# A change to a kernel

A Trainium2 kernel in raw Bass. Each change is traced through the code before it is run; then its result is given, and at the end why.

## The inputs

The reference program's inputs, by name, type and shape:

~~~text
x: float32 [16, 256, 128]
ctx_1024: float32 [16, 64, 128]
L0_xattn_Wq: float32 [128, 128]
L0_xattn_bq: float32 [128]
L0_xattn_Wk: float32 [128, 128]
L0_xattn_bk: float32 [128]
L0_xattn_Wv: float32 [128, 128]
L0_xattn_bv: float32 [128]
L0_xattn_Wo: float32 [128, 128]
L0_xattn_bo: float32 [128]
L0_ffn_Wr: float32 [128, 8]
L0_ffn_br: float32 [8]
L0_ffn_W1: float32 [8, 128, 512]
L0_ffn_b1: float32 [8, 512]
L0_ffn_W2: float32 [8, 512, 128]
L0_ffn_b2: float32 [8, 128]
~~~

## The kernel

This version passes the check below.

~~~python
import numpy as np
import concourse.bass as bass
from concourse import mybir
from contextlib import ExitStack
F32 = mybir.dt.float32
F32R = mybir.dt.float32r
U32 = mybir.dt.uint32
ALU = mybir.AluOpType
ACT = mybir.ActivationFunctionType
AX_X = mybir.AxisListType.X
P = 128
HEADS = 16
SLOTS = 4
EPS = 1e-5
_WIDTHS = [("ident", P), ("wq_t", P), ("wk_t", P), ("wr", 8), ("bq_col", 1), ("bk_col", 1), ("head_mask", SLOTS),
           ("half_mask", 2), ("max_rows", 2), ("v_fill", 32), ("wv_t", P), ("wo_t", P),
           ("bv_rep", P), ("bo_row", P), ("br_row", 8)]
COL = {}
_at = 0
for _name, _w in _WIDTHS:
    COL[_name] = (_at, _at + _w)
    _at += _w
CONST_W = _at
FIRST_W = COL["wv_t"][0]
def xattn_moe_kernel(nc, x, ctx_t, consts, experts, out):
    B, TOK, D = x.shape
    KEYS = ctx_t.shape[2]
    QT = TOK // P
    HD = D // HEADS
    FC = 4
    F = FC * P
    NE = experts.shape[0]
    HALF = P // 2
    GROUPS = 4
    PAIRS = HEADS // 2
    SCALE = 1.0 / float(np.sqrt(np.float32(HD)))
    assert D == P and QT == 2 and 2 * KEYS == P and HD == 8 and SLOTS == 4 and B == 16
    with ExitStack() as ctx:
        def sb(name, shape, dt=F32):
            return ctx.enter_context(nc.sbuf_tensor(name, shape, dt))
        def psum(name):
            return ctx.enter_context(nc.psum_tensor(name, [P, 2, TOK], F32))
        def sem(name):
            return ctx.enter_context(nc.semaphore(name))
        QB = 3
        cst = sb("cst", [P, CONST_W])
        ctx_sb = sb("ctx_sb", [P, B, KEYS])
        x_sb = sb("x_sb", [P, B, QT, D])
        minus_half = sb("minus_half", [P, QT])
        minus_one = sb("minus_one", [P, QT])
        eps_sb = sb("eps_sb", [P, QT])
        zeros = sb("zeros", [P, TOK])
        table_in = sb("table_in", [P, QT])
        stats1 = sb("stats1", [P, 2, QT, 6])
        mv1 = sb("mv1", [P, B, QT, 2])
        rstd1 = sb("rstd1", [P, B, QT, 1])
        ve1 = sb("ve1", [P, B, QT, 1])
        nm1 = sb("nm1", [P, B, QT, 1])
        shift1 = sb("shift1", [P, B, QT, 1])
        stats2 = sb("stats2", [P, 2, QT, 6])
        mv2 = sb("mv2", [P, 2, QT, 2])
        rstd2 = sb("rstd2", [P, 2, QT, 1])
        ve2 = sb("ve2", [P, 2, QT, 1])
        xn1 = sb("xn1", [P, B, QT, D])
        xn1_t = sb("xn1_t", [P, TOK])
        q_parts = sb("q_parts", [P, 2, 2, TOK], F32R)
        q_stack = sb("q_stack", [P, QB, SLOTS, TOK], F32R)
        k_parts = sb("k_parts", [P, 2, B * KEYS], F32R)
        k_stack = sb("k_stack", [P, SLOTS, B * KEYS])
        k_all = sb("k_all", [P, SLOTS, B * KEYS], F32R)
        k_diag = sb("k_diag", [P, SLOTS, B, 2, KEYS], F32R)
        v_all = sb("v_all", [P, B, PAIRS, 2 * HD, 2])
        negmax = sb("negmax", [P, 2, QT, HEADS])
        negmax_t = sb("negmax_t", [HEADS, 2, TOK], F32R)
        probs_t = sb("probs_t", [P, PAIRS, TOK])
        heads_sb = sb("heads_sb", [P, 2, TOK])
        numer = sb("numer", [P, 2, TOK])
        denom = sb("denom", [P, 2, TOK])
        inv_sum = sb("inv_sum", [P, TOK])
        attn_t = sb("attn_t", [P, TOK])
        bo_all = sb("bo_all", [P, D])
        x_bo = sb("x_bo", [P, 2, QT, D])
        x1 = sb("x1", [P, 3, QT, D])
        x1_b2 = sb("x1_b2", [P, QT, D])
        xn2 = sb("xn2", [P, 2, QT, D])
        xn2_t = sb("xn2_t", [P, 2, TOK])
        tok_sum = sb("tok_sum", [P, 2])
        route = sb("route", [1, NE])
        route_top = sb("route_top", [1, 8])
        expert_id = sb("expert_id", [1, 2, 8], U32)
        EW = F + FC + F + D
        ew = sb("ew", [P, 2, EW])
        hid_t = sb("hid_t", [P, FC, TOK])
        y_sb = sb("y_sb", [P, 2, QT, D])
        bank_a, bank_b, bank_c, bank_d, bank_e, bank_f, bank_g, bank_q = [psum(f"bank_{k}") for k in "abcdefgq"]
        MAX_BANK = [bank_a, bank_b, bank_c, bank_d]
        SCORE_BANK = [bank_e, bank_f, bank_a, bank_b]
        UP_BANK = [bank_c, bank_d]
        def const(name):
            a, b = COL[name]
            return cst[:, a:b]
        def const_col(name, k):
            a = COL[name][0] + k
            return cst[:, a:a + 1]
        def b1_of(par, c):
            return ew[:, par, F + c:F + c + 1]
        def w2_of(par, c):
            return ew[:, par, F + FC + c * D:F + FC + (c + 1) * D]
        def b2_of(par):
            return ew[:, par, F + FC + F:EW]
        def flat(bank):
            return bank.rearrange("p a t -> p (a t)")
        XLOADS = [0, 1, 2, 4, 10, B]
        PIECE = 4
        CLOADS = [0, 4, 8, B]
        STATS_AT = {-3: (0,), -2: (1,), 0: (2, 3), 1: (4, 5), 2: (6, 7), **{t: (t + 5,) for t in range(3, B - 5)}}
        SCALE_AT = {-3: ((0, 1),), -2: ((1, 2),), 0: ((2, 3),), 1: ((3, 4),), 2: ((4, 6),), 3: ((6, 8),),
                    **{t: ((t + 4, t + 5),) for t in range(4, B - 4)}}
        XN_AT = {1: (3,), 2: (4,), 3: (5,), 4: (6, 7), **{t: (t + 3,) for t in range(5, B - 3)}}
        LATE = 1
        ENDING = 2
        VLATE = 4
        FILLERS = {0: 2, 1: 2, 2: 2, 3: 2, 4: 2}
        RAMP = 5
        def late(n):
            return n < LATE
        def ending(n):
            return n >= ENDING
        ON_DVE = 2
        x_in = [sem(f"x_in{k}") for k in range(len(XLOADS) - 1)]
        cst_in = [sem(f"cst_in{k}") for k in range(2)]
        ctx_in = [sem(f"ctx_in{k}") for k in range(len(CLOADS) - 1)]
        kstack_in = [sem(f"kstack_in{k}") for k in range(3)]
        qstack_in = [sem(f"qstack_in{k}") for k in range(QB)]
        max_in = [sem(f"max_in{k}") for k in range(QB)]
        up_in = [sem(f"up_in{k}") for k in range(2)]
        down_in = [sem(f"down_in{k}") for k in range(2)]
        y_out = [sem(f"y_out{k}") for k in range(2)]
        numer_in = sem("numer_in")
        denom_in = sem("denom_in")
        qzero_done = sem("qzero_done")
        qzero_pool = sem("qzero_pool")
        klo_done = sem("klo_done")
        kall_dve = sem("kall_dve")
        kzero_dve = sem("kzero_dve")
        xn1_dve = sem("xn1_dve")
        bo_done = sem("bo_done")
        st1_raw = sem("st1_raw")
        st1_done = sem("st1_done")
        max_done = sem("max_done")
        qlo_done = sem("qlo_done")
        inv_done = sem("inv_done")
        x1_done = sem("x1_done")
        st2_raw = sem("st2_raw")
        st2_done = sem("st2_done")
        route_done = sem("route_done")
        top_done = sem("top_done")
        id_done = sem("id_done")
        y_done = sem("y_done")
        khi_done = sem("khi_done")
        kall_act = sem("kall_act")
        v_act = sem("v_act")
        xn1_act = sem("xn1_act")
        xn1t_done = sem("xn1t_done")
        qhi_done = sem("qhi_done")
        maxt_done = sem("maxt_done")
        hid_done = sem("hid_done")
        exp_done = sem("exp_done")
        heads_out = sem("heads_out")
        xn2t_done = sem("xn2t_done")
        k_proj = sem("k_proj")
        v_proj = sem("v_proj")
        bv_proj = sem("bv_proj")
        tr1_done = sem("tr1_done")
        q_proj = sem("q_proj")
        smax_done = sem("smax_done")
        tmax_done = sem("tmax_done")
        s_done = sem("s_done")
        pv_done = sem("pv_done")
        o_proj = sem("o_proj")
        tr2_done = sem("tr2_done")
        logit_done = sem("logit_done")
        up_done = sem("up_done")
        down_done = sem("down_done")
        zeros_set = sem("zeros_set")
        half_set = sem("half_set")
        kzero_pool = sem("kzero_pool")
        nm1_done = sem("nm1_done")
        shift1_done = sem("shift1_done")
        kdiag_done = sem("kdiag_done")
        vfill_done = sem("vfill_done")
        ve1_done = sem("ve1_done")
        rstd1_done = sem("rstd1_done")
        ve2_done = sem("ve2_done")
        rstd2_done = sem("rstd2_done")
        xn2_done = sem("xn2_done")
        attn_done = sem("attn_done")
        xbo_done = sem("xbo_done")
        x1b2_done = sem("x1b2_done")
        STEPS = range(-3, B + 6)
        def maxt_bank(n):
            return bank_d if n < RAMP else bank_f
        def live(n):
            return 0 <= n < B
        KGROUPS = [(0, PIECE), (PIECE, 2 * PIECE), (2 * PIECE, B)]
        def k_bank(g):
            return flat(bank_f) if g == 2 else bank_g[:, 1, :]
        def k_cols(g):
            return slice(KGROUPS[g][0] * KEYS, KGROUPS[g][1] * KEYS)
        def v_bank(c):
            return bank_g[:, c // 3, :]
        def cols_of(c):
            return slice(c * PIECE * KEYS, (c + 1) * PIECE * KEYS)
        block = ctx.enter_context(nc.Block())
        @block.sync
        def _(sp):
            def load_x(k):
                a, b = XLOADS[k], XLOADS[k + 1]
                sp.dma_start(x_sb[:, a:b], x[a:b].rearrange("b (p q) d -> p b q d", q=QT)).then_inc(x_in[k], 16)
            load_x(0)
            sp.dma_start(ctx_sb[:, 0:CLOADS[1]], ctx_t[0:CLOADS[1]].rearrange("b p k -> p b k")).then_inc(ctx_in[0], 16)
            load_x(1)
            load_x(2)
            def stack_k(g):
                cols = k_cols(g)
                if g == 0:
                    sp.wait_ge(kzero_dve, 1)
                else:
                    sp.wait_ge(kzero_pool, 1)
                sp.wait_ge(khi_done, g + 1)
                for row in range(2):
                    sp.dma_start(k_stack[row::4, :, cols], k_parts[:, 0, cols].bitcast(F32)
                                 ).then_inc(kstack_in[g], 16)
                sp.wait_ge(klo_done, g + 1)
                sp.dma_start(k_stack[2::4, :, cols], k_parts[:, 1, cols].bitcast(F32)).then_inc(kstack_in[g], 16)
            def stack_q_high(n):
                buf = n % QB
                sp.wait_ge(qhi_done, n + 1)
                if n <= 1:
                    sp.wait_ge(qzero_done, n + 1)
                if n == 2:
                    sp.wait_ge(qzero_pool, 1)
                if n >= QB:
                    sp.wait_ge(s_done, GROUPS * (n - QB + 1))
                for row in (0, 2):
                    sp.dma_start(q_stack[row::4, buf].bitcast(F32), q_parts[:, n % 2, 0, :].bitcast(F32)
                                 ).then_inc(qstack_in[buf], 16)
            def stack_q_low(n):
                buf = n % QB
                sp.wait_ge(qlo_done, n + 1)
                sp.dma_start(q_stack[1::4, buf].bitcast(F32), q_parts[:, n % 2, 1, :].bitcast(F32)
                             ).then_inc(qstack_in[buf], 16)
            def stack_max(n):
                buf = n % QB
                sp.wait_ge(maxt_done, n + 1)
                if n >= QB:
                    sp.wait_ge(s_done, GROUPS * (n - QB + 1))
                sp.dma_start(q_stack[3::32, buf].bitcast(F32), negmax_t[:, n % 2, :].bitcast(F32)
                             ).then_inc(max_in[buf], 16)
            def split_heads(n):
                sp.wait_ge(heads_out, n + 1)
                if n >= 2:
                    sp.wait_ge(inv_done, n - 1)
                sp.dma_start(denom[:, n % 2], heads_sb[1::2]).then_inc(denom_in, 16)
                if n >= 2:
                    sp.wait_ge(attn_done, n - 1)
                sp.dma_start(numer[:, n % 2], heads_sb[0::2]).then_inc(numer_in, 16)
            def load_expert(n):
                par = n % 2
                sp.wait_ge(id_done, n + 1)
                if n >= 2:
                    sp.wait_ge(down_done, n - 1)
                    sp.wait_ge(x1b2_done, n - 1)
                e = sp.value_load(expert_id[0:1, par, 0:1], min_val=0, max_val=NE - 1)
                for a, b, landed in ((0, F + FC, up_in), (F + FC, EW, down_in)):
                    sp.dma_start(ew[:, par, a:b], experts[bass.ds(e, 1), :, a:b].rearrange("o p c -> p (o c)")
                                 ).then_inc(landed[par], 16)
            def store_y(n):
                par = n % 2
                sp.wait_ge(y_done, n + 1)
                sp.dma_start(out[n:n + 1].rearrange("b (p q) d -> p (b q d)", q=QT),
                             y_sb[:, par].rearrange("p q d -> p (q d)")).then_inc(y_out[par], 16)
            for t in STEPS:
                if live(t - 6):
                    store_y(t - 6)
                if live(t - 2):
                    split_heads(t - 2)
                if live(t + 1) and t < RAMP:
                    stack_q_high(t + 1)
                if live(t - 4) and not late(t - 4):
                    load_expert(t - 4)
                if live(t):
                    stack_max(t)
                if live(t + 1) and t >= RAMP:
                    stack_q_high(t + 1)
                if live(t + 1):
                    stack_q_low(t + 1)
                if live(t - 4) and late(t - 4):
                    load_expert(t - 4)
                if t == -2:
                    stack_k(0)
                if t == -1:
                    load_x(3)
                if t == 2:
                    load_x(4)
                if t == 0:
                    stack_k(1)
                if t == 1:
                    stack_k(2)
            for par in range(2):
                sp.wait_ge(y_out[par], 16 * (B // 2))
        @block.gpsimd
        def _(pool):
            nc.gpsimd.memset(zeros[:], 0.0).then_inc(zeros_set, 1)
            nc.gpsimd.memset(minus_half[:], -0.5).then_inc(half_set, 1)
            nc.gpsimd.memset(eps_sb[:], EPS).then_inc(half_set, 1)
            nc.gpsimd.memset(minus_one[:], -1.0).then_inc(half_set, 1)
            nc.gpsimd.memset(k_stack[:, :, 4 * KEYS:], 0.0).then_inc(kzero_pool, 1)
            def zero_q():
                nc.gpsimd.memset(q_stack[:, 2].bitcast(F32), 0.0).then_inc(qzero_pool, 1)
            def scale1(a, b):
                group = slice(a, b)
                def like(c):
                    return c[:].unsqueeze(1).unsqueeze(3).to_broadcast([P, b - a, QT, 1])
                pool.wait_ge(st1_done, b)
                nc.gpsimd.tensor_tensor(ve1[:, group], mv1[:, group, :, 1:2], like(eps_sb), ALU.add
                                        ).then_inc(ve1_done, b - a)
                pool.wait_ge(ve1_done, b)
                nc.gpsimd.tensor_tensor(rstd1[:, group], ve1[:, group], like(minus_half), ALU.pow
                                        ).then_inc(rstd1_done, b - a)
                if a >= ON_DVE:
                    nc.gpsimd.tensor_tensor(nm1[:, group], mv1[:, group, :, 0:1], like(minus_one), ALU.mult
                                            ).then_inc(nm1_done, b - a)
                    pool.wait_ge(nm1_done, b - ON_DVE)
                    pool.wait_ge(rstd1_done, b)
                    nc.gpsimd.tensor_tensor(shift1[:, group], nm1[:, group], rstd1[:, group], ALU.mult
                                            ).then_inc(shift1_done, b - a)
            def norm2(n):
                par = n % 2
                pool.wait_ge(st2_done, n + 1)
                nc.gpsimd.tensor_tensor(ve2[:, par], mv2[:, par, :, 1:2], eps_sb[:].unsqueeze(2), ALU.add
                                        ).then_inc(ve2_done, 1)
                pool.wait_ge(ve2_done, n + 1)
                nc.gpsimd.tensor_tensor(rstd2[:, par], ve2[:, par], minus_half[:].unsqueeze(2), ALU.pow
                                        ).then_inc(rstd2_done, 1)
                pool.wait_ge(rstd2_done, n + 1)
                if n >= 2:
                    pool.wait_ge(tr2_done, n - 1)
                for q in range(QT):
                    nc.gpsimd.tensor_scalar(xn2[:, par, q, :], x1[:, n % 3, q, :], mv2[:, par, q, 0:1],
                                            rstd2[:, par, q, :], ALU.subtract, ALU.mult).then_inc(xn2_done, 1)
            def diag_k(c, h):
                some = slice(PIECE * c, PIECE * (c + 1))
                pool.wait_ge(kstack_in[min(c, 2)], 16 * 3)
                nc.gpsimd.tensor_scalar(k_diag[:, :, some, h, :],
                                        k_stack[:, :, cols_of(c)].rearrange("p s (b k) -> p s b k", k=KEYS),
                                        const_col("half_mask", h), const_col("max_rows", h), ALU.mult, ALU.add
                                        ).then_inc(kdiag_done, 1)
            def fill_v(c):
                mine = v_all[:, PIECE * c:PIECE * (c + 1)].rearrange("p b c r k -> p (b c) (r k)")
                nc.gpsimd.tensor_copy(mine, const("v_fill").unsqueeze(1).to_broadcast([P, PIECE * PAIRS, 32])
                                      ).then_inc(vfill_done, 1)
            def add_bo(n):
                if n == 0:
                    pool.wait_ge(bo_done, 1)
                if n >= 2:
                    pool.wait_ge(x1_done, n - 1)
                nc.gpsimd.tensor_tensor(x_bo[:, n % 2], x_sb[:, n],
                                        bo_all[:].unsqueeze(1).to_broadcast([P, QT, D]), ALU.add
                                        ).then_inc(xbo_done, 1)
            def normalise_heads(n):
                pool.wait_ge(inv_done, n + 1)
                pool.wait_ge(numer_in, 16 * (n + 1))
                if n >= 1:
                    pool.wait_ge(o_proj, n)
                nc.gpsimd.tensor_tensor(attn_t[:], numer[:, n % 2], inv_sum[:], ALU.mult).then_inc(attn_done, 1)
            def add_b2(n):
                par = n % 2
                pool.wait_ge(down_in[par], 16 * (n // 2 + 1))
                if n >= 1:
                    pool.wait_ge(y_done, n)
                nc.gpsimd.tensor_tensor(x1_b2[:], x1[:, n % 3], b2_of(par).unsqueeze(1).to_broadcast([P, QT, D]),
                                        ALU.add).then_inc(x1b2_done, 1)
            pool.wait_ge(half_set, 3)
            for t in STEPS:
                if t == 0:
                    pool.wait_ge(xn1_dve, 2 * QT)
                    zero_q()
                    fill_v(0)
                    diag_k(0, 0)
                    diag_k(0, 1)
                if t == 1:
                    fill_v(1)
                if t == 2:
                    fill_v(2)
                    fill_v(3)
                if live(t - 3):
                    normalise_heads(t - 3)
                if live(t - 5) and t > RAMP:
                    add_b2(t - 5)
                for a, b in SCALE_AT.get(t, ()):
                    scale1(a, b)
                if live(t - 2):
                    add_bo(t - 2)
                if live(t - 3):
                    norm2(t - 3)
                if live(t - 5) and t <= RAMP:
                    add_b2(t - 5)
                if t == 1:
                    diag_k(1, 0)
                    diag_k(1, 1)
                if t in (5, 6, 7, 8):
                    diag_k((t - 1) // 2, (t - 1) % 2)
        @block.scalar
        def _(act):
            act.dma_start(cst[:, 0:FIRST_W], consts[:, 0:FIRST_W]).then_inc(cst_in[0], 16)
            act.dma_start(cst[:, FIRST_W:], consts[:, FIRST_W:]).then_inc(cst_in[1], 16)
            for k in (1, 2):
                some = slice(CLOADS[k], CLOADS[k + 1])
                act.dma_start(ctx_sb[:, some], ctx_t[some].rearrange("b p k -> p b k")).then_inc(ctx_in[k], 16)
            act.wait_ge(half_set, 1)
            nc.scalar.activation(table_in[:], minus_half[:], ACT.Exp)
            def high_k(g):
                act.wait_ge(k_proj, g + 1)
                nc.scalar.activation(k_parts[:, 0, k_cols(g)], k_bank(g), ACT.Identity, bias=const("bk_col")
                                     ).then_inc(khi_done, 1)
            def place_k(c, slots):
                act.wait_ge(khi_done, min(c, 2) + 1)
                for m in slots:
                    nc.scalar.activation(k_all[:, m, cols_of(c)], k_parts[:, 0, cols_of(c)].bitcast(F32), ACT.Copy,
                                         scale=const_col("head_mask", m)).then_inc(kall_act, 1)
            def v_of(c):
                act.wait_ge(v_proj, max(c + 1, 4) if c >= 2 else c + 1)
                act.wait_ge(vfill_done, c + 1)
                for h in range(2):
                    rows = slice(HALF * h, HALF * (h + 1))
                    mine = v_all[rows, PIECE * c:PIECE * (c + 1)].rearrange("p b c r k -> p (b c) r k")
                    nc.scalar.copy(mine[:, :, HD * h:HD * (h + 1), 0],
                                   v_bank(c)[rows].rearrange("p (c d) -> p c d", d=HD)).then_inc(v_act, 1)
            def normalise_x(n):
                act.wait_ge(shift1_done, n + 1 - ON_DVE)
                for q in range(QT):
                    nc.scalar.activation(xn1[:, n, q, :], x_sb[:, n, q, :], ACT.Identity, bias=shift1[:, n, q, :],
                                         scale=rstd1[:, n, q, :]).then_inc(xn1_act, 1)
            def high_q(n):
                par = n % 2
                act.wait_ge(q_proj, n + 1)
                if n >= 2:
                    act.wait_ge(qstack_in[(n - 2) % QB], 48 * ((n - 2) // QB + 1))
                    act.wait_ge(smax_done, n - 1)
                nc.scalar.activation(q_parts[:, par, 0, :], bank_q[:, 1, :], ACT.Identity,
                                     bias=const("bq_col")).then_inc(qhi_done, 1)
            def exp_group(n, g):
                act.wait_ge(s_done, GROUPS * n + g + 1)
                if g == 0 and n >= 1:
                    act.wait_ge(pv_done, n)
                nc.scalar.activation(probs_t[:, 2 * g:2 * g + 2, :], SCORE_BANK[g][:], ACT.Exp,
                                     scale=SCALE).then_inc(exp_done, 1)
            def copy_heads(n):
                act.wait_ge(pv_done, n + 1)
                if n >= 1:
                    act.wait_ge(numer_in, 16 * n)
                    act.wait_ge(denom_in, 16 * n)
                nc.scalar.copy(heads_sb[:], bank_g[:]).then_inc(heads_out, 1)
            def xn2_transposed(n):
                par = n % 2
                act.wait_ge(tr2_done, n + 1)
                if n >= 2:
                    act.wait_ge(up_done, 2 * (n - 1))
                    act.wait_ge(logit_done, n - 1)
                nc.scalar.activation(xn2_t[:, par, :], bank_f[:, 0, :], ACT.Identity,
                                     accum_out=tok_sum[:, par:par + 1]).then_inc(xn2t_done, 1)
            def max_transposed(n):
                par = n % 2
                act.wait_ge(tmax_done, n + 1)
                if n >= 2:
                    act.wait_ge(max_in[(n - 2) % QB], 16 * ((n - 2) // QB + 1))
                nc.scalar.copy(negmax_t[:, par, :], maxt_bank(n)[0:HEADS, 0, :]).then_inc(maxt_done, 1)
            def xn1_transposed(n):
                act.wait_ge(tr1_done, n + 1)
                if n >= 1:
                    act.wait_ge(q_proj, n)
                nc.scalar.copy(xn1_t[:], bank_e[:, 0, :]).then_inc(xn1t_done, 1)
            def relu(n, half):
                par = n % 2
                if half == 0:
                    act.wait_ge(up_in[par], 16 * (n // 2 + 1))
                    if n >= 1:
                        act.wait_ge(down_done, n)
                for c in (2 * half, 2 * half + 1):
                    act.wait_ge(up_done, 2 * n + half + 1)
                    nc.scalar.activation(hid_t[:, c, :], UP_BANK[half][:, c % 2, :], ACT.Relu,
                                         bias=b1_of(par, c)).then_inc(hid_done, 1)
            for t in STEPS:
                if t == -2:
                    high_k(0)
                    place_k(0, (3,))
                if live(t - 4) and not late(t - 4) and not ending(t - 4):
                    xn2_transposed(t - 4)
                if live(t - 2):
                    copy_heads(t - 2)
                if live(t + 1) and t < RAMP:
                    xn1_transposed(t + 1)
                    high_q(t + 1)
                if t == 0:
                    high_k(1)
                if live(t - 4) and late(t - 4):
                    xn2_transposed(t - 4)
                if live(t - 1):
                    exp_group(t - 1, 0)
                    exp_group(t - 1, 1)
                if live(t) and t < RAMP:
                    max_transposed(t)
                if live(t - 1):
                    exp_group(t - 1, 2)
                    exp_group(t - 1, 3)
                if t == 0:
                    v_of(0)
                    normalise_x(2)
                    high_k(2)
                    place_k(1, range(SLOTS))
                if t == 1:
                    v_of(1)
                if t == VLATE:
                    v_of(2)
                    v_of(3)
                if live(t + 1) and t >= RAMP:
                    high_q(t + 1)
                if live(t) and t >= RAMP:
                    max_transposed(t)
                if live(t - 5):
                    relu(t - 5, 0)
                    relu(t - 5, 1)
                for n in XN_AT.get(t, ()):
                    normalise_x(n)
                if live(t + 2) and t >= RAMP - 1:
                    xn1_transposed(t + 2)
                if t in (5, 6):
                    place_k(2, (2 * t - 10, 2 * t - 9))
                if t in (7, 8):
                    place_k(3, (2 * t - 14, 2 * t - 13))
                if live(t - 3) and ending(t - 3):
                    xn2_transposed(t - 3)
        @block.tensor
        def _(pe):
            ident = const("ident")
            def keep_busy(bank, times):
                for _ in range(times):
                    nc.tensor.matmul(bank[:, 1, :], zeros[:, 0:P], zeros[:], start=True, stop=True)
            pe.wait_ge(zeros_set, 1)
            keep_busy(bank_f, 4)
            pe.wait_ge(cst_in[0], 16)
            def project_k(g):
                pe.wait_ge(ctx_in[g], 16)
                if g == 1:
                    pe.wait_ge(klo_done, 1)
                if g == 2:
                    pe.wait_ge(bo_done, 1)
                nc.tensor.matmul(k_bank(g), const("wk_t"), ctx_sb[:, KGROUPS[g][0]:KGROUPS[g][1]],
                                 start=True, stop=True).then_inc(k_proj, 1)
            def project_v(c):
                if c == 0:
                    pe.wait_ge(cst_in[1], 16)
                    pe.wait_ge(klo_done, 2)
                if c == 1:
                    pe.wait_ge(klo_done, 2)
                    pe.wait_ge(v_act, 2)
                if c == 2:
                    pe.wait_ge(heads_out, VLATE - 1)
                    pe.wait_ge(x1_done, VLATE - 2)
                for k in range(PIECE):
                    for h in range(2):
                        mm = nc.tensor.matmul(v_bank(c)[HALF * h:HALF * (h + 1), k * HALF:(k + 1) * HALF],
                                              ctx_sb[:, PIECE * c + k, :], const("wv_t")[:, HALF * h:HALF * (h + 1)],
                                              start=True, stop=True, tile_position=(0, HALF * h))
                mm.then_inc(v_proj, 1)
            def project_bv():
                pe.wait_ge(cst_in[1], 16)
                nc.tensor.matmul(bank_f[:, 0, 0:P], const("bv_rep"), const("wo_t"), start=True, stop=True
                                 ).then_inc(bv_proj, 1)
            def scores_for_max(n):
                par = n % 2
                pe.wait_ge(qhi_done, n + 1)
                pe.wait_ge(kall_dve, 1)
                pe.wait_ge(kall_act, 4 * (n // PIECE) + 1)
                if n >= 1:
                    pe.wait_ge(max_done, 4 * n)
                if 1 <= n <= RAMP:
                    pe.wait_ge(maxt_done, n)
                if n >= 2:
                    pe.wait_ge(exp_done, GROUPS * (n - 1))
                if n >= 6:
                    pe.wait_ge(hid_done, 4 * (n - 5))
                for q in range(QT):
                    for tile in range(4):
                        rows = slice(32 * tile, 32 * (tile + 1))
                        mm = nc.tensor.matmul(MAX_BANK[tile][:, q, :], q_parts[rows, par, 0, q * P:(q + 1) * P],
                                              k_all[rows, :, n * KEYS:(n + 1) * KEYS], start=True, stop=True,
                                              tile_position=(32 * tile, 0))
                mm.then_inc(smax_done, 1)
            def heads_product(n):
                if live(n - 4):
                    pe.wait_ge(y_done, n - 3)
                elif live(n - 2):
                    pe.wait_ge(x1_done, n - 1)
                if n >= 1:
                    pe.wait_ge(heads_out, n)
                if n == 0:
                    pe.wait_ge(v_act, 4)
                if n == VLATE - 1:
                    pe.wait_ge(v_act, 8)
                pe.wait_ge(exp_done, GROUPS * (n + 1))
                for c in range(PAIRS):
                    tile, a = c % 4, c // 4
                    mm = nc.tensor.matmul(bank_g[32 * tile:32 * (tile + 1), a, :],
                                          v_all[:, n, c].rearrange("p r k -> p (r k)"), probs_t[:, c, :],
                                          start=True, stop=True, tile_position=(0, 32 * tile))
                mm.then_inc(pv_done, 1)
            def logits(n):
                par = n % 2
                pe.wait_ge(xn2t_done, n + 1)
                if late(n) and n + 4 < RAMP:
                    pe.wait_ge(qlo_done, n + 6)
                elif live(n + 4):
                    pe.wait_ge(qlo_done, n + 5)
                if n >= 1:
                    pe.wait_ge(route_done, n)
                nc.tensor.matmul(bank_q[0:1, 0, 0:NE], tok_sum[:, par:par + 1], const("wr"),
                                 start=True, stop=True).then_inc(logit_done, 1)
            def scores_t(n):
                buf = n % QB
                pe.wait_ge(qstack_in[buf], 48 * (n // QB + 1))
                pe.wait_ge(max_in[buf], 16 * (n // QB + 1))
                if n < 3 * PIECE:
                    pe.wait_ge(kdiag_done, 2 * (n // PIECE + 1))
                else:
                    pe.wait_ge(kdiag_done, 8)
                if n == 0:
                    pe.wait_ge(klo_done, 3)
                pe.wait_ge(xn1t_done, min(n + 3, B))
                for shalf in range(2):
                    if shalf == 0 and n >= 3:
                        pe.wait_ge(xn2t_done, n - 2)
                    if shalf == 1 and live(n + 1):
                        pe.wait_ge(max_done, 4 * (n + 1) + 2)
                    for low in range(2):
                        for i in range(2):
                            rows = slice(HALF * i, HALF * (i + 1))
                            slot = 2 * shalf + low
                            mm = nc.tensor.matmul(SCORE_BANK[2 * shalf + i][:, low, :],
                                                  k_diag[rows, slot, n].rearrange("p h k -> p (h k)"),
                                                  q_stack[rows, buf, slot, :], start=True, stop=True)
                            if low == 1:
                                mm.then_inc(s_done, 1)
            def project_o(n):
                pe.wait_ge(attn_done, n + 1)
                if live(n + 1):
                    pe.wait_ge(heads_out, n + 2)
                elif live(n - 3):
                    pe.wait_ge(y_done, n - 2)
                for q in range(QT):
                    mm = nc.tensor.matmul(bank_g[:, 0, q * P:(q + 1) * P], attn_t[:, q * P:(q + 1) * P],
                                          const("wo_t"), start=True, stop=True)
                mm.then_inc(o_proj, 1)
            def project_q(n):
                pe.wait_ge(xn1t_done, n + 1)
                if n >= 1:
                    pe.wait_ge(qlo_done, n)
                if n <= RAMP:
                    if live(n - 6):
                        pe.wait_ge(route_done, n - 5)
                elif live(n - 5):
                    pe.wait_ge(route_done, n - 4)
                nc.tensor.matmul(bank_q[:, 1, :], const("wq_t"), xn1_t[:], start=True, stop=True
                                 ).then_inc(q_proj, 1)
            def transpose_max(n):
                par = n % 2
                pe.wait_ge(max_done, 4 * (n + 1))
                if n >= RAMP:
                    pe.wait_ge(exp_done, GROUPS * (n - 1) + 2)
                for q in range(QT):
                    mm = nc.tensor.transpose(maxt_bank(n)[0:HEADS, 0, q * P:(q + 1) * P], negmax[:, par, q, :], ident)
                mm.then_inc(tmax_done, 1)
            def up(n, half):
                par = n % 2
                if half == 0:
                    pe.wait_ge(up_in[par], 16 * (n // 2 + 1))
                if live(n + 5):
                    pe.wait_ge(max_done, 4 * (n + 5) + 3 + half)
                elif n >= 1:
                    pe.wait_ge(hid_done, 4 * (n - 1) + 2 * half + 2)
                for c in (2 * half, 2 * half + 1):
                    mm = nc.tensor.matmul(UP_BANK[half][:, c % 2, :], ew[:, par, c * P:(c + 1) * P],
                                          xn2_t[:, par, :], start=True, stop=True)
                mm.then_inc(up_done, 1)
            def transpose1(n):
                if n < ON_DVE:
                    pe.wait_ge(xn1_dve, QT * (n + 1))
                else:
                    pe.wait_ge(xn1_act, QT * (n + 1 - ON_DVE))
                if live(n - 3):
                    pe.wait_ge(exp_done, GROUPS * (n - 3) + 1)
                if n >= 1:
                    pe.wait_ge(xn1t_done, n)
                for q in range(QT):
                    mm = nc.tensor.transpose(bank_e[:, 0, q * P:(q + 1) * P], xn1[:, n, q, :], ident)
                mm.then_inc(tr1_done, 1)
            def down(n, half):
                par = n % 2
                if half == 0:
                    pe.wait_ge(down_in[par], 16 * (n // 2 + 1))
                    if live(n + 2):
                        pe.wait_ge(x1_done, n + 3)
                    elif n >= 1:
                        pe.wait_ge(y_done, n)
                pe.wait_ge(hid_done, 4 * n + 2 * half + 2)
                for c in (2 * half, 2 * half + 1):
                    for q in range(QT):
                        mm = nc.tensor.matmul(bank_g[:, 0, q * P:(q + 1) * P], hid_t[:, c, q * P:(q + 1) * P],
                                              w2_of(par, c), start=(c == 0 and q == 0), stop=(c == FC - 1),
                                              skip_group_check=True)
                if half == 1:
                    mm.then_inc(down_done, 1)
            def transpose2(n):
                par = n % 2
                pe.wait_ge(xn2_done, QT * (n + 1))
                if live(n + 3) and n + 3 >= RAMP:
                    pe.wait_ge(maxt_done, n + 4)
                elif live(n + 2):
                    pe.wait_ge(exp_done, GROUPS * (n + 2) + 2)
                else:
                    pe.wait_ge(xn2t_done, n)
                for q in range(QT):
                    mm = nc.tensor.transpose(bank_f[:, 0, q * P:(q + 1) * P], xn2[:, par, q, :], ident)
                mm.then_inc(tr2_done, 1)
            for t in STEPS:
                if t == -2:
                    project_k(0)
                    keep_busy(bank_f, 2)
                if live(t):
                    scores_for_max(t)
                if live(t - 4) and not late(t - 4) and not ending(t - 4):
                    transpose2(t - 4)
                if live(t - 2):
                    heads_product(t - 2)
                if live(t + 1) and t < RAMP:
                    transpose1(t + 1)
                    project_q(t + 1)
                if t == -1:
                    project_bv()
                if t == 0:
                    project_k(1)
                if t == 3:
                    project_o(0)
                if live(t - 4) and late(t - 4):
                    transpose2(t - 4)
                if live(t - 4) and not late(t - 4):
                    logits(t - 4)
                if live(t - 1):
                    scores_t(t - 1)
                if live(t) and t < RAMP:
                    transpose_max(t)
                if t == 0:
                    project_v(0)
                    project_k(2)
                if t == 1:
                    project_v(1)
                if live(t - 3) and t > 3:
                    project_o(t - 3)
                if t == VLATE:
                    project_v(2)
                    project_v(3)
                if t in FILLERS:
                    keep_busy(bank_c, FILLERS[t])
                if live(t - 4) and late(t - 4):
                    logits(t - 4)
                if live(t + 1) and t >= RAMP:
                    project_q(t + 1)
                if live(t) and t >= RAMP:
                    transpose_max(t)
                if live(t - 5):
                    up(t - 5, 0)
                    up(t - 5, 1)
                if live(t + 2) and t >= RAMP - 1:
                    transpose1(t + 2)
                if live(t - 5):
                    down(t - 5, 0)
                    down(t - 5, 1)
                if live(t - 3) and ending(t - 3):
                    transpose2(t - 3)
        @block.vector
        def _(dve):
            nc.vector.memset(k_stack[:, :, 0:4 * KEYS], 0.0).then_inc(kzero_dve, 1)
            nc.vector.memset(q_stack[:, 0].bitcast(F32), 0.0).then_inc(qzero_done, 1)
            def low_k(g):
                dve.wait_ge(khi_done, g + 1)
                nc.vector.scalar_tensor_tensor(
                    out=k_parts[:, 1, k_cols(g)], in0=k_bank(g), scalar=const("bk_col"),
                    in1=k_parts[:, 0, k_cols(g)].bitcast(F32), op0=ALU.add, op1=ALU.subtract).then_inc(klo_done, 1)
            def place_k():
                dve.wait_ge(khi_done, 1)
                for m in range(3):
                    st = nc.vector.tensor_scalar(k_all[:, m, cols_of(0)], k_parts[:, 0, cols_of(0)].bitcast(F32),
                                                 const_col("head_mask", m), None, ALU.mult)
                st.then_inc(kall_dve, 1)
            def add_bias_rows():
                dve.wait_ge(bv_proj, 1)
                nc.vector.tensor_tensor(bo_all[:], bank_f[:, 0, 0:P], const("bo_row"), ALU.add).then_inc(bo_done, 1)
            def normalise_x(n):
                dve.wait_ge(rstd1_done, n + 1)
                for q in range(QT):
                    nc.vector.tensor_scalar(xn1[:, n, q, :], x_sb[:, n, q, :], mv1[:, n, q, 0:1],
                                            rstd1[:, n, q, :], ALU.subtract, ALU.mult).then_inc(xn1_dve, 1)
            def add_y(n):
                par = n % 2
                dve.wait_ge(down_done, n + 1)
                dve.wait_ge(x1b2_done, n + 1)
                if n >= 2:
                    dve.wait_ge(y_out[par], 16 * (n // 2))
                nc.vector.tensor_tensor(y_sb[:, par], bank_g[:, 0, :].rearrange("p (q d) -> p q d", q=QT),
                                        x1_b2[:], ALU.add).then_inc(y_done, 1)
            def reduce_max(n, tiles):
                par = n % 2
                if tiles[0] == 0:
                    dve.wait_ge(smax_done, n + 1)
                    if n >= 2:
                        dve.wait_ge(tmax_done, n - 1)
                for tile in tiles:
                    nc.vector.tensor_reduce(negmax[:, par, :, SLOTS * tile:SLOTS * (tile + 1)],
                                            MAX_BANK[tile][:].rearrange("p q (s k) -> p q s k", k=KEYS),
                                            AX_X, ALU.max, negate=True).then_inc(max_done, 1)
            def route_logits(n):
                dve.wait_ge(logit_done, n + 1)
                if n >= 1:
                    dve.wait_ge(id_done, n)
                nc.vector.scalar_tensor_tensor(out=route[:], in0=bank_q[0:1, 0, 0:NE], scalar=1.0 / TOK,
                                               in1=const("br_row")[0:1], op0=ALU.mult, op1=ALU.add
                                               ).then_inc(route_done, 1)
            def route_best(n):
                dve.wait_ge(route_done, n + 1)
                nc.vector.max(route_top[:], route[:]).then_inc(top_done, 1)
                dve.wait_ge(top_done, n + 1)
                if n >= 2:
                    dve.wait_ge(up_in[n % 2], 16 * (n // 2))
                nc.vector.max_index(expert_id[:, n % 2, :], route_top[:], route[:]).then_inc(id_done, 1)
            def add_x1(n):
                par = n % 2
                dve.wait_ge(o_proj, n + 1)
                dve.wait_ge(xbo_done, n + 1)
                if n >= 3:
                    dve.wait_ge(x1b2_done, n - 2)
                nc.vector.tensor_tensor(x1[:, n % 3], bank_g[:, 0, :].rearrange("p (q d) -> p q d", q=QT),
                                        x_bo[:, par], ALU.add).then_inc(x1_done, 1)
            def stats2_of(n):
                par = n % 2
                dve.wait_ge(x1_done, n + 1)
                for q in range(QT):
                    st = nc.vector.bn_stats(stats2[:, par, q, :], x1[:, n % 3, q, :])
                st.then_inc(st2_raw, 1)
                dve.wait_ge(st2_raw, n + 1)
                if n >= 2:
                    dve.wait_ge(xn2_done, QT * (n - 1))
                for q in range(QT):
                    st = nc.vector.bn_aggr(mv2[:, par, q, :], stats2[:, par, q, :])
                st.then_inc(st2_done, 1)
            def stats1_of(n):
                par = n % 2
                for k, first in enumerate(XLOADS[:-1]):
                    if n == first:
                        dve.wait_ge(x_in[k], 16)
                for q in range(QT):
                    st = nc.vector.bn_stats(stats1[:, par, q, :], x_sb[:, n, q, :])
                st.then_inc(st1_raw, 1)
                dve.wait_ge(st1_raw, n + 1)
                for q in range(QT):
                    st = nc.vector.bn_aggr(mv1[:, n, q, :], stats1[:, par, q, :])
                st.then_inc(st1_done, 1)
            def low_q(n):
                par = n % 2
                dve.wait_ge(qhi_done, n + 1)
                if n >= 2:
                    dve.wait_ge(qstack_in[(n - 2) % QB], 48 * ((n - 2) // QB + 1))
                nc.vector.scalar_tensor_tensor(
                    out=q_parts[:, par, 1, :], in0=bank_q[:, 1, :], scalar=const("bq_col"),
                    in1=q_parts[:, par, 0, :].bitcast(F32), op0=ALU.add, op1=ALU.subtract
                ).then_inc(qlo_done, 1)
            def invert_sums(n):
                dve.wait_ge(denom_in, 16 * (n + 1))
                if n >= 1:
                    dve.wait_ge(attn_done, n)
                nc.vector.reciprocal(inv_sum[:], denom[:, n % 2]).then_inc(inv_done, 1)
            for t in STEPS:
                if t == -2:
                    normalise_x(0)
                    dve.wait_ge(cst_in[0], 16)
                    place_k()
                if t == -1:
                    low_k(0)
                    normalise_x(1)
                if live(t - 6):
                    add_y(t - 6)
                if live(t):
                    reduce_max(t, (0, 1))
                if live(t - 4) and not late(t - 4):
                    route_logits(t - 4)
                if t == 1:
                    low_k(2)
                if live(t):
                    reduce_max(t, (2, 3))
                if live(t - 4) and not late(t - 4):
                    route_best(t - 4)
                if live(t + 1) and 0 <= t < RAMP:
                    low_q(t + 1)
                if t == 0:
                    low_k(1)
                    nc.vector.memset(q_stack[:, 1].bitcast(F32), 0.0).then_inc(qzero_done, 1)
                if live(t - 3):
                    add_x1(t - 3)
                    stats2_of(t - 3)
                if live(t - 4) and late(t - 4):
                    route_logits(t - 4)
                    route_best(t - 4)
                if live(t + 1) and t >= RAMP:
                    low_q(t + 1)
                for n in STATS_AT.get(t, ()):
                    stats1_of(n)
                if t == -1:
                    low_q(0)
                    dve.wait_ge(cst_in[1], 16)
                    add_bias_rows()
                if live(t - 2):
                    invert_sums(t - 2)
_ARGS = ["x", "ctx_t", "consts", "experts"]
def kernel(**inputs):
    import concourse.bacc as _bacc
    from concourse.bass_utils import run_bass_kernel_spmd as _run
    a = {k: np.asarray(v) for k, v in inputs.items()}
    x, ctx = a["x"], a["ctx_1024"]
    B, TOK, D = x.shape
    KEYS = ctx.shape[1]
    W1, W2 = a["L0_ffn_W1"], a["L0_ffn_W2"]
    NE, _, F = W1.shape
    HD = D // HEADS
    f32 = np.float32
    feature = np.arange(D).reshape(2, 2, SLOTS, HD)
    rows_of = feature.transpose(0, 1, 3, 2).reshape(D)
    by_slot = feature.reshape(2, 2, 2, 2, HD)
    value_order = by_slot.transpose(1, 2, 0, 3, 4).reshape(D)
    out_order = by_slot.transpose(0, 3, 1, 4, 2).reshape(D)
    parts = {name: np.zeros((P, b - a_), f32) for name, (a_, b) in COL.items()}
    parts["ident"][:] = np.eye(P, dtype=f32)
    parts["wq_t"][:] = a["L0_xattn_Wq"].T[:, rows_of]
    parts["wk_t"][:] = a["L0_xattn_Wk"].T[:, rows_of]
    parts["wv_t"][:] = a["L0_xattn_Wv"].T[:, value_order]
    parts["wo_t"][:] = a["L0_xattn_Wo"].T[out_order]
    parts["bo_row"][:] = a["L0_xattn_bo"][None]
    parts["wr"][:] = a["L0_ffn_Wr"]
    parts["br_row"][:] = a["L0_ffn_br"][None]
    parts["bq_col"][:, 0] = a["L0_xattn_bq"][rows_of]
    parts["bk_col"][:, 0] = a["L0_xattn_bk"][rows_of]
    row = np.arange(P)
    h_of, s_of = (row // 32) % 2, row % SLOTS
    parts["head_mask"][:] = s_of[:, None] == np.arange(SLOTS)[None]
    parts["half_mask"][:] = h_of[:, None] == np.arange(2)[None]
    parts["max_rows"][:] = (h_of[:, None] == np.arange(2)[None]) & ((row % 32) == 3)[:, None]
    by_key = (row // KEYS)[:, None] == (np.arange(2 * HD) // HD)[None]
    parts["v_fill"][:, 1::2] = by_key
    parts["bv_rep"][:] = a["L0_xattn_bv"][out_order][:, None]
    consts = np.concatenate([parts[name] for name in COL], axis=1)
    experts = np.concatenate([
        W1,
        a["L0_ffn_b1"].reshape(NE, F // P, P).transpose(0, 2, 1),
        W2.reshape(NE, F // P, P, D).transpose(0, 2, 1, 3).reshape(NE, P, F // P * D),
        np.broadcast_to(a["L0_ffn_b2"][:, None, :], (NE, P, D)),
    ], axis=2)
    arrays = {"x": x, "ctx_t": ctx.transpose(0, 2, 1), "consts": consts, "experts": experts}
    nc = _bacc.Bacc("TRN2", target_bir_lowering=False, num_devices=1)
    in_map, args = {}, []
    for name in _ARGS:
        v = np.ascontiguousarray(arrays[name])
        in_map[f"in_{name}"] = v
        args.append(nc.dram_tensor(f"in_{name}", v.shape, mybir.dt.from_np(v.dtype), kind="ExternalInput").ap())
    args.append(nc.dram_tensor("out_y", x.shape, F32, kind="ExternalOutput").ap())
    xattn_moe_kernel(nc, *args)
    r = _run(nc, [in_map], core_ids=[0])
    return r.results[0]["out_y"]
~~~

## The check

Each version is built for the chip and then run in the instruction-level simulator with its race detector on. The run must end, and the outputs must be finite and agree with the reference within bounds. A version can fail by a data race, a semaphore race, a deadlock, NaN or inf, wrong values, a read of memory that it has not written, or a refusal by the build. The simulator fills memory that was never written with NaN and refuses most reads of bytes that still belong to an earlier tile.

## Change 1, to the kernel above

~~~diff
--- before.py
+++ after.py
@@ -119,8 +119,8 @@
         XN_AT = {1: (3,), 2: (4,), 3: (5,), 4: (6, 7), **{t: (t + 3,) for t in range(5, B - 3)}}
         LATE = 1
         ENDING = 2
-        VLATE = 4
-        FILLERS = {0: 2, 1: 2, 2: 2, 3: 2, 4: 2}
+        V_AT = {1: 1, 2: 2, 3: 3}
+        FILLERS = {1: 2, 2: 1, 3: 1, 4: 2}
         RAMP = 5
         def late(n):
             return n < LATE
@@ -430,7 +430,7 @@
                     nc.scalar.activation(k_all[:, m, cols_of(c)], k_parts[:, 0, cols_of(c)].bitcast(F32), ACT.Copy,
                                          scale=const_col("head_mask", m)).then_inc(kall_act, 1)
             def v_of(c):
-                act.wait_ge(v_proj, max(c + 1, 4) if c >= 2 else c + 1)
+                act.wait_ge(v_proj, c + 1)
                 act.wait_ge(vfill_done, c + 1)
                 for h in range(2):
                     rows = slice(HALF * h, HALF * (h + 1))
@@ -519,11 +519,8 @@
                     normalise_x(2)
                     high_k(2)
                     place_k(1, range(SLOTS))
-                if t == 1:
-                    v_of(1)
-                if t == VLATE:
-                    v_of(2)
-                    v_of(3)
+                if t in V_AT:
+                    v_of(V_AT[t])
                 if live(t + 1) and t >= RAMP:
                     high_q(t + 1)
                 if live(t) and t >= RAMP:
@@ -565,9 +562,10 @@
                 if c == 1:
                     pe.wait_ge(klo_done, 2)
                     pe.wait_ge(v_act, 2)
-                if c == 2:
-                    pe.wait_ge(heads_out, VLATE - 1)
-                    pe.wait_ge(x1_done, VLATE - 2)
+                if c >= 2:
+                    pe.wait_ge(heads_out, c - 1)
+                if c == 3:
+                    pe.wait_ge(x1_done, 1)
                 for k in range(PIECE):
                     for h in range(2):
                         mm = nc.tensor.matmul(v_bank(c)[HALF * h:HALF * (h + 1), k * HALF:(k + 1) * HALF],
@@ -607,8 +605,8 @@
                     pe.wait_ge(heads_out, n)
                 if n == 0:
                     pe.wait_ge(v_act, 4)
-                if n == VLATE - 1:
-                    pe.wait_ge(v_act, 8)
+                if n in (1, 2):
+                    pe.wait_ge(v_act, 4 + 2 * n)
                 pe.wait_ge(exp_done, GROUPS * (n + 1))
                 for c in range(PAIRS):
                     tile, a = c % 4, c // 4
@@ -743,8 +741,12 @@
                     transpose2(t - 4)
                 if live(t - 2):
                     heads_product(t - 2)
+                if t == 0:
+                    keep_busy(bank_e, 1)
                 if live(t + 1) and t < RAMP:
                     transpose1(t + 1)
+                    if 2 <= t < RAMP - 1:
+                        keep_busy(bank_f, 1)
                     project_q(t + 1)
                 if t == -1:
                     project_bv()
@@ -758,18 +760,17 @@
                     logits(t - 4)
                 if live(t - 1):
                     scores_t(t - 1)
+                if t == 0:
+                    keep_busy(bank_e, 2)
                 if live(t) and t < RAMP:
                     transpose_max(t)
                 if t == 0:
                     project_v(0)
                     project_k(2)
-                if t == 1:
-                    project_v(1)
+                if t in V_AT:
+                    project_v(V_AT[t])
                 if live(t - 3) and t > 3:
                     project_o(t - 3)
-                if t == VLATE:
-                    project_v(2)
-                    project_v(3)
                 if t in FILLERS:
                     keep_busy(bank_c, FILLERS[t])
                 if live(t - 4) and late(t - 4):
~~~

### Trace

1. Hunks in order.
- Constants: `VLATE` goes; `V_AT = {1: 1, 2: 2, 3: 3}`; `FILLERS` loses t=0 and has 2, 1, 1, 2 at t=1..4 (bank_c).
- `v_of`: the v_proj wait becomes c+1 for every c (bank_g, v_all, v_act).
- ACT loop: v_of(1), (2), (3) at t=1, 2, 3.
- `project_v`: c>=2 waits heads_out >= c-1; c==3 also waits x1_done >= 1.
- `heads_product`: n=1 waits v_act 6, n=2 waits v_act 8; the n=3 wait goes.
- PE loop: keep_busy on bank_e at t=0, once before transpose1(1) and twice after the scores_t place; keep_busy(bank_f, 1) at t=2 and 3 between transpose1 and project_q.
- PE loop: project_v(1..3) at t=1..3, before `project_o(t - 3)`.

2. Names. Printed uses of `VLATE` were the ACT and PE loop tests, `project_v` and `heads_product`. All four are replaced. c=0 is still emitted by the separate `if t == 0` branches on both engines. Each c is therefore projected once and copied once, giving v_proj 4 and v_act 8 in total.

3. v_proj counts. PE emits c=0, 1, 2, 3 at t=0, 1, 2, 3, and the increment sits on the last matmul of each. Matmuls complete in program order, so v_proj >= 3 means project_v(2) has landed, and 4 means c=3. Does the old 4 still matter for c=2? It covered c=3 following directly into the same bank, half 1, which would collide with ACT reading half 0. Now project_v(3) is a step later, behind heads_product(1), which waits v_act 6. ACT's read for c=2 is over by then.

4. Bank_g at t=1 and 2. project_v(1) writes half 0 after klo_done 2 and v_act 2. v_of(1) brings v_act to 4. At t=2 heads_product(0) waits `v_act, 4` and exp_done 4, then writes both halves. ACT copy_heads(0) reads the bank and sets heads_out 1. project_v(2) waits `heads_out, c - 1` = 1, so it cannot overwrite the head products early. Could DVE be reading bank_g then? The first add_x1 needs o_proj 1, issued at t=3, and the DVE K residuals for g=0 and 1 are covered by klo_done 2. No reader remains.

5. Bank_g at t=3. heads_product(1) waits heads_out 1 and v_act 4+2 = 6, so v_of(2) has read half 0. project_o(0) waits attn_done 1 and heads_out 2, then writes half 0. DVE add_x1(0) reads it. project_v(3) writes `bank_g[:, 1, :]` (3//3 = 1). The half differs but the 2 KiB bank is the same: 2*256*4 = 2048 bytes. The Trainium skill's PSUM page calls TensorE and VectorE on one bank and quadrant a collision even at disjoint columns. `pe.wait_ge(x1_done, 1)` is exactly add_x1(0)'s completion, and heads_out 2 covers copy_heads(1).

6. Bank_g at t=4. heads_product(2) waits x1_done 1, heads_out 2 and v_act 4+4 = 8, so v_of(3) has finished half 1. No bank_g instruction stands between project_v(3) and it. project_o(1) follows with heads_out 3. heads_product(3) at t=5 waits x1_done 2 and heads_out 3; v_act 8 was already observed by PE at n=2, so the removed wait at n=3 leaves nothing open.

7. v_all contents. Batches 8..11 need c=2 and batches 12..15 need c=3. Both are complete before n=1 and n=2 respectively, well ahead. The fill must precede the copy: Pool emits fill_v(2) and fill_v(3) at the start of t=2, and v_of(c) waits vfill_done c+1, that is 3 and 4. project_v(2) and (3) read ctx_sb batches 8..15; project_k(2) at t=0 already waited ctx_in[2], whose load covers 8 to 16.

8. Cycles from earlier waits. v_of(2) in ACT t=2 needs Pool to leave t=1, where diag_k(1, h) waits kstack_in[1] = 48. SP issues that at the end of its t=0 from khi_done 2, klo_done 2, maxt_done 1 and qlo_done 2. Those come from t=0 work of ACT and DVE, and none needs PE at t=3. heads_product(1) waiting v_act 6 therefore closes no loop.
project_v(3) waits x1_done 1. DVE t=3 does reduce_max(3), low_q(4), then add_x1(0). Their PE inputs are scores_for_max(3), project_q(4) and project_o(0), all issued earlier in PE t=3. Pool's attn_done 1 needs inv_done 1 (DVE t=2) and numer_in 16 (SP t=2), and add_bo(0) is Pool t=2. heads_out 2 comes from copy_heads(1), first in ACT t=3, before v_of(3). v_of(3) then needs exp groups of n=2 and max_transposed(3), both fed by PE before project_v(3). All can advance.

9. keep_busy(bank_e) at t=0. It writes bank_e[:, 1, :]. Is ACT still reading half 0 for xn1_transposed(0)? PE's project_q(0) at t=-1 waited xn1t_done 1, so no. The later pair follows project_q(1), which waited xn1t_done 2, and scores_t is not live at t=0. The first Exp read of bank_e comes after scores_t(0) at t=1, which rewrites both halves with start=True. No accumulation is open in that bank.

10. keep_busy(bank_f) at t=2 and 3. Readers of bank_f are the bias rows (bo_done, waited by project_k(2)), the K copies of g=2 (klo_done 3, waited by scores_t(0), and low_k follows khi_done), Exp group 1, and from t=4 xn2_transposed. At t=2 heads_product(0) already waited exp_done 4; at t=3 heads_product(1) waited 8. The scores of n=0 and n=1 are consumed, and scores_t(1) or scores_t(2) comes after the filler. maxt_bank is bank_d below RAMP. Nothing live is overwritten.

11. Fillers on bank_c. For t=1..4 they follow transpose_max(t), which waits max_done 4(t+1), so DVE has read all four max banks. The t=0 one is only removed. UP_BANK[0] is bank_c but is first written at t=5. zeros is covered by zeros_set, and 256 columns of fp32 are 1 KiB, inside a bank.

12. Operands. The projections keep their shapes and tile positions, with outputs of 64 partitions starting at 0 or 64. No SBUF is added.

13. Weighing. No fault was found. The riskiest new access is project_v(3) writing bank_g while DVE may read the output projection of n=0; `pe.wait_ge(x1_done, 1)` closes it, and v_act 8 before heads_product(2) closes the other side. The forecast is a pass.

Verdict before the run: it passes the check (chance of passing: 94 in 100).

### Result

The version passed the check. It also gave the right result on a Trainium2 chip.

## Why change 1 passed

A near version failed with a data race:

~~~text
PsumBankConflict: PSUM bank conflict (core 0): DVE READ(bank_g) and the earlier PE WRITE(bank_g) both use PSUM bank 6, partitions 0-31, and nothing orders them: the earlier instruction is PE instruction #146 and engine DVE is only synchronized with PE instructions through #129.
Prior Instruction I-1972 :  PE Matmult out=[dt.float32@bank_g_set+448:[[512, 64], [1, 64]]] in=[dt.float32@cst_set+434:[[954, 128], [1, 64]], dt.float32@ctx_sb_set+960:[[1024, 128], [1, 64]]] start_tensor_calc=True stop_tensor_calc=True tile_size=(128, 64) tile_position=(0, 0) 
[cut]
~~~

From that version to this one:

~~~diff
--- before.py
+++ after.py
@@ -565,4 +565,6 @@
                 if c >= 2:
                     pe.wait_ge(heads_out, c - 1)
+                if c == 3:
+                    pe.wait_ge(x1_done, 1)
                 for k in range(PIECE):
                     for h in range(2):
~~~

The change could most easily have broken in `project_v(3)`. It writes `bank_g[:, 1, :]` at t=3, after `project_o(0)` filled half 0 of the same 2 KiB bank for DVE's `add_x1(0)`. A different half is no protection: the PSUM page counts any two engines on one bank and quadrant as a collision, even at disjoint columns.

The line that keeps it right is `pe.wait_ge(x1_done, 1)` under `if c == 3:`. `add_x1(0)` raises that count when it completes, so PE starts only after DVE's read.

The near version lacks exactly those two lines. Its message names a PE write at `bank_g_set+448` reading `ctx_sb_set+960`. Offset 448 is 256 + 3*64 and 960 is 15*64, so this is the k=3, h=0 matmul of `project_v(3)`, for batch 15. The DVE reader is given only as a read of bank_g; it is likely `add_x1(0)`, whose wait on `o_proj` covers `project_o(0)` but not the later write. That fits DVE being synchronized only through #129 while the write is #146.

On the other side, `pe.wait_ge(v_act, 4 + 2 * n)` gives 8 at n=2 and holds `heads_product(2)` until `v_of(3)` has read the bank.

The trace in hindsight. The forecast was right. Step 5 decided it: it saw that half 1 shares the bank with DVE's read and named `x1_done` 1 as the closing wait, the line whose absence fails in the near version. The recounts agree: `v_act` reaches 2, 4, 6, 8 for c = 0 to 3; `heads_product(1)` waits 6 and `heads_product(2)` waits 8; 2*256*4 = 2048 bytes. The pass settles step 8's question of a cycle through `x1_done` 1, and the simulator reported no conflict for the added fillers on bank_e and bank_f in steps 9 and 10. The correct chip result agrees but does not by itself prove the ordering. No step rested on left-out lines.

To carry over. When a matmul group is moved earlier into a PSUM bank that another engine also reads, check that PE waits for that reader's completion before writing, even when the write uses the other half of the bank.
